# Rebalancing the end of the graph loop and the first head across engines: final normalisation moved to GpSimd, mask products drained earlier, casts and the layer-3 mask brought forward

A Trainium2 kernel in raw Bass, reviewed for correctness before it was run.

## The reference

~~~python
import numpy as np
import jax
import jax.numpy as jnp
def _softmax(x, axis=-1):
    return jax.nn.softmax(x, axis=axis)
def _gelu(x):
    return jax.nn.gelu(x, approximate=True)
def _silu(x):
    return jax.nn.silu(x)
def _sigmoid(x):
    return jax.nn.sigmoid(x)
def _layernorm(x, axis=-1, eps=1e-05):
    m = jnp.mean(x, axis=axis, keepdims=True)
    v = jnp.var(x, axis=axis, keepdims=True)
    return (x - m) / jnp.sqrt(v + eps)
def _scatter_add(tgt, idx, src, axis=0):
    return tgt.at[idx].add(src)
def _segment_sum(src, seg, n):
    return jax.ops.segment_sum(src, seg, n)
kernel_name = 'mk_adj_resnorm_d4_adj_r2_b7a286'
def setup_inputs(seed: int=0):
    np.random.seed(seed)
    _w = jnp.asarray
    def _rec_inputs():
        import jax
        import jax.numpy as jnp
        _gk = jax.random.key(seed)
        x = -0.0002928 + 1 * jax.random.normal(jax.random.fold_in(_gk, 1), (8, 1024, 128), jnp.float32)
        _a = jax.random.bernoulli(jax.random.fold_in(_gk, 2), 0.015625, (8, 1024, 1024))
        adj = _a.astype(jnp.int32)
        return (x, adj)
    x, adj = _rec_inputs()
    def _L0_gnn_setup():
        import jax, jax.numpy as jnp
        import numpy as np
        LEAKY_SLOPE = 0.2
        MASK_VAL = -9000000000000000.0
        key = jax.random.key(seed)
        k1, k2, k3 = jax.random.split(key, 3)
        B, N, D = (256, 64, 128)
        hidden = jax.random.normal(k1, (B, N, D), dtype=jnp.float32)
        adj = jax.random.randint(k2, (B, N, N), 0, 5)
        a = jax.random.normal(k3, (4, D), dtype=jnp.float32) * 0.1
        return {'hidden': hidden, 'adj': adj, 'a': a}
    _L0_gnn_all = _L0_gnn_setup()
    _L0_gnn_in = {k: v for k, v in _L0_gnn_all.items() if k in ('a',)}
    del _L0_gnn_all
    def _L1_gnn_setup():
        import jax, jax.numpy as jnp
        import numpy as np
        B, N, D = (128, 50, 128)
        NEG = -9000000000000000.0
        LEAKY_SLOPE = 0.2
        key = jax.random.key(seed)
        ks = jax.random.split(key, 6)
        hidden = jax.random.normal(ks[0], (B, N, D), dtype=jnp.float32)
        adj = jax.random.randint(ks[1], (B, N, N), 0, 5)
        a_0 = jax.random.normal(ks[2], (D, 1), dtype=jnp.float32) * 0.05
        a_1 = jax.random.normal(ks[3], (D, 1), dtype=jnp.float32) * 0.05
        a_2 = jax.random.normal(ks[4], (D, 1), dtype=jnp.float32) * 0.05
        a_3 = jax.random.normal(ks[5], (D, 1), dtype=jnp.float32) * 0.05
        return {'hidden': hidden, 'adj': adj, 'a_0': a_0, 'a_1': a_1, 'a_2': a_2, 'a_3': a_3}
    _L1_gnn_all = _L1_gnn_setup()
    _L1_gnn_in = {k: v for k, v in _L1_gnn_all.items() if k in ('a_0', 'a_1', 'a_2', 'a_3')}
    del _L1_gnn_all
    def _L2_gnn_setup():
        import jax, jax.numpy as jnp
        import numpy as np
        B, L, IN = (16, 512, 128)
        H, C = (4, 32)
        key = jax.random.key(seed)
        k1, k2, k3, k4, k5, k6 = jax.random.split(key, 6)
        x = jax.random.normal(k1, (B, L, IN), dtype=jnp.float32)
        adj = jax.random.randint(k2, (B, L, L), 0, 2, dtype=jnp.int32)
        s_w = (6.0 / (IN + H * C)) ** 0.5
        W = jax.random.uniform(k3, (H * C, IN), jnp.float32, -s_w, s_w)
        b = jnp.zeros((H * C,), jnp.float32)
        s_a = (6.0 / (1 + C)) ** 0.5
        att_src = jax.random.uniform(k4, (1, H, C), jnp.float32, -s_a, s_a)
        att_dst = jax.random.uniform(k5, (1, H, C), jnp.float32, -s_a, s_a)
        return {'x': x, 'adj': adj, 'W': W, 'b': b, 'att_src': att_src, 'att_dst': att_dst}
    _L2_gnn_all = _L2_gnn_setup()
    _L2_gnn_in = {k: v for k, v in _L2_gnn_all.items() if k in ('W', 'b', 'att_src', 'att_dst')}
    del _L2_gnn_all
    def _L3_gnn_setup():
        import jax, jax.numpy as jnp
        import numpy as np
        B, N = (4, 1024)
        IN_F, OUT_F, H = (128, 128, 8)
        HD = OUT_F // H
        ALPHA = 0.2
        TIME_DECAY = 0.1
        key = jax.random.key(seed)
        k1, k2, k3, k4, k5 = jax.random.split(key, 5)
        node_features = jax.random.normal(k1, (B, N, IN_F), dtype=jnp.float32)
        adj_matrix = jax.random.randint(k2, (B, N, N), 0, 2, dtype=jnp.int32)
        time_matrix = jax.random.uniform(k3, (B, N, N), dtype=jnp.float32)
        def xavier(k, shape, fan_in, fan_out):
            bound = 1.414 * np.sqrt(6.0 / (fan_in + fan_out))
            return jax.random.uniform(k, shape, minval=-bound, maxval=bound, dtype=jnp.float32)
        W = xavier(k4, (H, IN_F, HD), IN_F, HD)
        a = xavier(k5, (H, 2 * HD, 1), 2 * HD, 1)
        return {'node_features': node_features, 'adj_matrix': adj_matrix, 'time_matrix': time_matrix, 'W': W, 'a': a}
    _L3_gnn_all = _L3_gnn_setup()
    _L3_gnn_in = {k: v for k, v in _L3_gnn_all.items() if k in ('W', 'a')}
    del _L3_gnn_all
    return {'x': x, 'adj': adj, 'L0_gnn_a': _L0_gnn_in['a'], 'L1_gnn_a_0': _L1_gnn_in['a_0'], 'L1_gnn_a_1': _L1_gnn_in['a_1'], 'L1_gnn_a_2': _L1_gnn_in['a_2'], 'L1_gnn_a_3': _L1_gnn_in['a_3'], 'L2_gnn_W': _L2_gnn_in['W'], 'L2_gnn_b': _L2_gnn_in['b'], 'L2_gnn_att_src': _L2_gnn_in['att_src'], 'L2_gnn_att_dst': _L2_gnn_in['att_dst'], 'L3_gnn_W': _L3_gnn_in['W'], 'L3_gnn_a': _L3_gnn_in['a']}
def reference(x, adj, L0_gnn_a, L1_gnn_a_0, L1_gnn_a_1, L1_gnn_a_2, L1_gnn_a_3, L2_gnn_W, L2_gnn_b, L2_gnn_att_src, L2_gnn_att_dst, L3_gnn_W, L3_gnn_a):
    import jax
    import jax.numpy as jnp
    def _L0_gnn_ref(hidden, adj, a):
        import jax, jax.numpy as jnp
        import numpy as np
        LEAKY_SLOPE = 0.2
        MASK_VAL = -9000000000000000.0
        e = jnp.einsum('kd,bid,bjd->kbij', a, hidden, hidden)
        e = jnp.where(e >= 0, e, LEAKY_SLOPE * e)
        mask = jnp.full(e.shape[1:], MASK_VAL, dtype=e.dtype)
        alpha = jnp.where(adj == 1, e[0], mask)
        alpha = jnp.where(adj == 2, e[1], alpha)
        alpha = jnp.where(adj == 3, e[2], alpha)
        alpha = jnp.where(adj == 4, e[3], alpha)
        alpha = jax.nn.softmax(alpha, axis=-1)
        return jnp.matmul(alpha, hidden)
    def _L1_gnn_ref(hidden, adj, a_0, a_1, a_2, a_3):
        import jax, jax.numpy as jnp
        import numpy as np
        B, N, D = (128, 50, 128)
        NEG = -9000000000000000.0
        LEAKY_SLOPE = 0.2
        A = jnp.concatenate([a_0, a_1, a_2, a_3], axis=1)
        e = jnp.einsum('bid,bjd,dk->bkij', hidden, hidden, A)
        e = jax.nn.leaky_relu(e, negative_slope=LEAKY_SLOPE)
        scores = jnp.full_like(e[:, 0], NEG)
        scores = jnp.where(adj == 1, e[:, 0], scores)
        scores = jnp.where(adj == 2, e[:, 1], scores)
        scores = jnp.where(adj == 3, e[:, 2], scores)
        scores = jnp.where(adj == 4, e[:, 3], scores)
        attn = jax.nn.softmax(scores, axis=-1)
        return jnp.einsum('bij,bjd->bid', attn, hidden)
    def _L2_gnn_ref(x, adj, W, b, att_src, att_dst):
        import jax, jax.numpy as jnp
        import numpy as np
        B, L, IN = (16, 512, 128)
        H, C = (4, 32)
        Bx, Lx, _ = x.shape
        Hh, Cc = (att_src.shape[1], att_src.shape[2])
        xp = (x @ W.T + b).reshape(Bx, Lx, Hh, Cc)
        a_src = jnp.einsum('blhc,hc->bhl', xp, att_src[0])
        a_dst = jnp.einsum('blhc,hc->bhl', xp, att_dst[0])
        scores = jax.nn.leaky_relu(a_src[:, :, None, :] + a_dst[:, :, :, None], negative_slope=0.2)
        eye = jnp.eye(Lx, dtype=bool)
        mask = jnp.where((adj > 0) | eye, 0.0, -jnp.inf)
        alpha = jax.nn.softmax(scores + mask[:, None, :, :], axis=-1)
        out = jnp.einsum('bhij,bjhc->bihc', alpha, xp)
        return out.reshape(Bx, Lx, Hh * Cc)
    def _L3_gnn_ref(node_features, adj_matrix, time_matrix, W, a):
        import jax, jax.numpy as jnp
        import numpy as np
        B, N = (4, 1024)
        IN_F, OUT_F, H = (128, 128, 8)
        HD = OUT_F // H
        ALPHA = 0.2
        TIME_DECAY = 0.1
        current_time = jnp.max(time_matrix)
        time_weights = jnp.exp(-TIME_DECAY * (current_time - time_matrix))
        h = jnp.einsum('bni,hio->bhno', node_features, W)
        a_src = a[:, :HD, 0]
        a_dst = a[:, HD:, 0]
        e_i = jnp.einsum('bhnd,hd->bhn', h, a_src)
        e_j = jnp.einsum('bhnd,hd->bhn', h, a_dst)
        e = e_i[:, :, :, None] + e_j[:, :, None, :]
        e = jax.nn.leaky_relu(e, negative_slope=ALPHA)
        e = e * time_weights[:, None, :, :]
        mask = adj_matrix[:, None, :, :] == 0
        e = jnp.where(mask, -jnp.inf, e)
        attention = jax.nn.softmax(e, axis=-1)
        out = jnp.einsum('bhij,bhjo->bhio', attention, h)
        out = jnp.transpose(out, (0, 2, 1, 3)).reshape(node_features.shape[0], node_features.shape[1], -1)
        return jax.nn.elu(out)
    x = _layernorm(x + _L0_gnn_ref(x, adj, L0_gnn_a), axis=-1)
    x = _layernorm(x + _L1_gnn_ref(x, adj, L1_gnn_a_0, L1_gnn_a_1, L1_gnn_a_2, L1_gnn_a_3), axis=-1)
    x = _layernorm(x + _L2_gnn_ref(x, adj, L2_gnn_W, L2_gnn_b, L2_gnn_att_src, L2_gnn_att_dst), axis=-1)
    x = _layernorm(x + _L3_gnn_ref(x, adj, adj, L3_gnn_W, L3_gnn_a), axis=-1)
    return x
_drawn_inputs = setup_inputs
def setup_inputs(seed=0):
    import zlib
    import numpy as np
    out = dict(_drawn_inputs(seed))
    spreads = {'L2_gnn_b': (0.0, 0.1)}
    factors = {}
    for name, (base, spread) in spreads.items():
        noise = np.random.default_rng([zlib.crc32(name.encode()), seed]).standard_normal(out[name].shape)
        drawn = base * np.exp(spread * noise) if base else spread * noise
        out[name] = jnp.asarray(drawn.astype(out[name].dtype))
    for name, factor in factors.items():
        out[name] = (out[name] * factor).astype(out[name].dtype)
    return out
~~~

## The kernel before

This version passed the check below.

Parts that the change does not touch are left out, as marked.

~~~python
import concourse.bass as bass
from concourse import mybir
from concourse.alu_op_type import AluOpType as ALU
from contextlib import ExitStack
F32 = mybir.dt.float32
BF16 = mybir.dt.bfloat16
I32 = mybir.dt.int32
ACT = mybir.ActivationFunctionType
AX = mybir.AxisListType
B, N, D = 8, 1024, 128
T = N // 128
HALF = N // 2
SLOPE = 0.2
DECAY = 0.1
EPS = 1e-5
BIG = 4.5e16
STEEP = 1e30
NP = 3
SCANNED = 2
CODED = 3
CREDIT = 1
class Steps:
# ... lines 23 to 26 left out
        self.n += 1
    def carry(self):
        self.eng.sem_inc(self.sem, 1)
        self.n += 1
    def wait(self):
        self.eng.wait_ge(self.sem, self.base + self.n)
class Heads:
    def __init__(self, layer, heads):
        self.layer, self.H, self.C = layer, heads, D // heads
        self.W = self.C + 1
        self.QCOL = D + heads
        self.cols = D + 2 * heads
L2, L3 = Heads(2, 4), Heads(3, 8)
CT = 2
CHUNKS = T // CT
MV_BEFORE = 3
MV_BETWEEN = 2
STEPPED = 6
def is_head(h, n):
    return isinstance(h, int) and h == n
def is_last(h, H):
    return isinstance(h, int) and h == H - 1
class AttentionSems:
    def __init__(self, sem, l):
        self.t_ready = sem(f"t_ready_{l}")
        self.xt_done = sem(f"xt_done_{l}")
        self.at_done = sem(f"at_done_{l}")
        self.s_ready = sem(f"s_ready_{l}")
        self.lift_done = sem(f"lift_done_{l}")
        self.e_done = sem(f"e_done_{l}")
        self.nm_ready = sem(f"nm_ready_{l}")
# ... lines 58 to 134 left out
def build(nc, x, adj, a0, a10, a11, a12, a13, w2, b2, src2, dst2, w3, a3, out):
    ctx = ExitStack()
    with ctx:
        def sb(name, shape, dt=F32):
            return ctx.enter_context(nc.sbuf_tensor(name, shape, dt))
        def sem(name):
            return ctx.enter_context(nc.semaphore(name))
# ... lines 142 to 170 left out
        X = [sb("X0", [128, T, D]), sb("X1", [128, T, D]), sb("y_out", [128, T, D])]
        xT = sb("xT", [128, N])
        aT = sb("aT", [128, N])
        G = sb("G", [128, 2, T, N], BF16)
        scratch = G[:, :, :, :].rearrange("p a t n -> p (a t n)").bitcast(F32)
        E = [scratch[:, 0:N], scratch[:, N:2 * N]]
        P = [scratch[:, 2 * N:3 * N], scratch[:, 3 * N:4 * N]]
        PT = [scratch[:, 4 * N:5 * N], scratch[:, 5 * N:6 * N]]
        EK = scratch[:, 6 * N:7 * N]
        NK = scratch[:, 7 * N:7 * N + HALF].bitcast(BF16)
# ... lines 181 to 187 left out
        Z = sb("Z", [128, T, D])
# ... lines 189 to 192 left out
        XP = sb("XP", [128, T, 144])
# ... lines 194 to 196 left out
        QB = [sb("QB0", [128, N]), sb("QB1", [128, N])]
# ... lines 198 to 204 left out
        R = sb("R", [128, T, 8])
# ... lines 206 to 209 left out
        ZT, PX, PM = (parts_f[:, k * N:(k + 1) * N] for k in range(3))
        VG = UVf[:, 0:T * L3.W].rearrange("p (t c) -> p t c", t=T)
# ... lines 212 to 216 left out
        O = UVf[:, 0:N].rearrange("p (t c) -> p t c", t=T)
        OE = UVf[:, N:2 * N].rearrange("p (t c) -> p t c", t=T)
        rd = sb("rd", [128, T * 8])
        bank = [ctx.enter_context(nc.psum_tensor(f"bank{i}", [128, 2, HALF], F32)) for i in range(4)]
        SP = [bank[0][:, :, :].rearrange("p a n -> p (a n)"), bank[1][:, :, :].rearrange("p a n -> p (a n)")]
        PTP = bank[2][:, :, :].rearrange("p a n -> p (a n)")
# ... lines 223 to 225 left out
        OP = [bank[2][:, 0, :], bank[2][:, 1, :]]
        Q3 = bank[3][:, :, :].rearrange("p a n -> p (a n)")
        def views(L):
            W, H = L.W, L.H
# ... lines 230 to 246 left out
        scan_sq = sem("scan_sq")
        flag_steps = sem("flag_steps")
        flag_rep = sem("flag_rep")
        x_loaded = sem("x_loaded")
        x0_ready = sem("x0_ready")
        code_done = sem("code_done")
        neg_done = sem("neg_done")
        others_done = sem("others_done")
        rden_done = sem("rden_done")
        resid_done = sem("resid_done")
        stats_done = sem("stats_done")
        mv_done = sem("mv_done")
        ct_ready = sem("ct_ready")
        ct_evac = sem("ct_evac")
        out_stored = sem("out_stored")
        out_room = sem("out_room")
        wait_taken = sem("wait_taken")
        dve_steps = sem("dve_steps")
        DVE_PER = 256
        s01 = [AttentionSems(sem, l) for l in range(2)]
        s23 = {l: HeadsSems(sem, l) for l in (2, 3)}
        kind = KindSems(sem, "kinds")
        gen = GeneralSems(sem, 3)
        block = ctx.enter_context(nc.Block())
        x_v = x.rearrange("b (t p) d -> b p t d", p=128)
        out_v = out.rearrange("b (t p) d -> b p t d", p=128)
        adj_v = adj.rearrange("b (t p) n -> b p t n", p=128)
        n_weight_dmas = 13
        n_att_dmas = 24
        def combine(eng, L, b, h):
            s, H, C, W = s23[L.layer], L.H, L.C, L.W
# ... lines 278 to 283 left out
            eng.wait_ge(s.o_evac, 2 * (H * b + h) + 2)
            eng.tensor_tensor(own, own, tth[:, :, W:2 * W], ALU.subtract).then_inc(s.combined, 1)
            eng.wait_ge(s.combined, 3 * n + 1)
            eng.tensor_tensor(own, own, R[:, :, bass.ds(h, 1)].to_broadcast([128, T, W]), ALU.mult)\
               .then_inc(s.combined, 1)
            eng.wait_ge(s.combined, 3 * n + 2)
            eng.tensor_tensor(own, own, tth[:, :, 0:W], ALU.add).then_inc(s.combined, 1)
        @block.sync
        def _(sp):
# ... lines 293 to 315 left out
            def load_x(b, g):
                sp.wait_ge(x0_ready, b + CREDIT)
                sp.sem_inc(wait_taken, 1)
                sp.dma_start(x_in[:, :, :], x_v[g]).then_inc(x_loaded, 16)
            def load_chunk(b, g, c):
                sp.wait_ge(code_done, T * b + CT * (c - 1) + CODED)
                sp.sem_inc(wait_taken, 1)
                sp.dma_start(adj_in[:, c % 2, :, :], adj_v[g, :, CT * c:CT * c + CT, :]).then_inc(adj_loaded[c % 2], 16)
            def rest(b, g, general):
                for c in range(2, CHUNKS):
                    load_chunk(b, g, c)
                if general:
                    for i in range(T):
                        if i == 0:
                            sp.wait_ge(gen.q_evac, L3.H * g + CREDIT)
                            sp.sem_inc(wait_taken, 1)
                            sp.wait_ge(s23[2].x_done, T * (b + 1))
                        else:
                            sp.wait_ge(gen.row_less, T * g + i)
                        sp.sem_inc(wait_taken, 1)
                        sp.dma_start(adj_row, adj_v[g, :, i, :]).then_inc(gen.row_loaded, 16)
            def graphs(base, general):
# ... lines 338 to 347 left out
            with sp.If(general != 0):
                with sp.Fori(0, B) as g:
                    for c in range(CHUNKS):
                        sp.wait_ge(scan_max, CHUNKS * g + c - 1 + SCANNED)
                        sp.sem_inc(wait_taken, 1)
                        sp.dma_start(adj_in[:, c % 2, :, :], adj_v[g, :, CT * c:CT * c + CT, :])\
                          .then_inc(scan_loaded[c % 2], 16)
                sp.wait_ge(scan_max, CHUNKS * B + SCANNED)
                load_x(B, 0)
                load_chunk(B, 0, 0)
                load_chunk(B, 0, 1)
                graphs(B, True)
            with sp.Else():
                sp.nop()
            sp.nop()
        @block.gpsimd
        def _(pool):
            pool.sem_inc(scan_max, SCANNED)
            pool.sem_inc(code_done, CODED)
            for s in (x0_ready, s23[3].t_ready, s23[3].x_done,
                      gen.q_evac, out_room, s23[2].o_ready, s23[3].o_ready):
                pool.sem_inc(s, CREDIT)
            pool.memset(att[2][:, :], 0.0).then_inc(att_zero, 1)
            pool.memset(att[3][:, :], 0.0).then_inc(att_zero, 1)
            pool.memset(identf[:, :], 0.0).then_inc(const_done, 1)
            pool.memset(identb[:, :], 0.0).then_inc(const_done, 1)
            pool.memset(ones[:, :], 1.0).then_inc(const_done, 1)
            pool.memset(neg_half[:, :], -0.5).then_inc(const_done, 1)
            pool.memset(exponent[:, :], -0.5).then_inc(const_done, 1)
            pool.memset(sel[:, :, :], 0.0).then_inc(const_done, 1)
            pool.memset(q_parts[:, :], 0.0).then_inc(const_done, 1)
            pool.wait_ge(const_done, 7)
            for n in range(NP):
                pool.affine_select(out=sel[:, :, :], in_=sel[:, :, :], compare_op=ALU.not_equal, fill=1.0,
                                   base=-32 * n, pattern=[[-1, 9], [0, 128]], channel_multiplier=1)\
                    .then_inc(sel_done, 1)
# ... lines 384 to 387 left out
            def inverse_root(s, want, c0, c1):
                pool.wait_ge(s.var_ready, want)
                pool.tensor_tensor(rstd[:, c0:c1], vare[:, c0:c1], exponent[:, c0:c1], ALU.pow)\
                    .then_inc(s.rstd_ready, 1)
            def copy_x(b):
                pool.wait_ge(x_loaded, 16 * (b + 1))
                pool.wait_ge(s23[3].t_ready, 2 * b + CREDIT)
                pool.sem_inc(wait_taken, 1)
                pool.tensor_copy(X[0][:, :, :], x_in[:, :, :]).then_inc(x0_ready, 1)
            def combine_heads(L, b):
                with pool.Fori(0, L.H - 1) as h:
                    combine(pool, L, b, h)
                    pool.wait_ge(s23[L.layer].combined, 3 * ((L.H - 1) * b + h + 1))
                    pool.sem_inc(wait_taken, 1)
            def graph(b, g, last, general):
                for l in range(2):
                    for i in range(T):
                        inverse_root(s01[l], T * b + i + 1, i, i + 1)
                combine_heads(L2, b)
                for hf in range(2):
                    inverse_root(s23[2], 2 * b + hf + 1, T // 2 * hf, T // 2 * (hf + 1))
                if not last:
                    copy_x(b + 1)
                if not general:
                    combine_heads(L3, b)
                for hf in range(2):
                    inverse_root(s23[3], 2 * b + hf + 1, T // 2 * hf, T // 2 * (hf + 1))
                pool.wait_ge(s23[3].x_done, T * (b + 1) + CREDIT)
                pool.dma_start(out_v[g], X[2][:, :, :]).then_inc(out_stored, 16)
                pool.wait_ge(out_stored, 16 * (b + 1))
                pool.sem_inc(out_room, 1)
            def graphs(base, general):
                copy_x(base)
                with pool.Fori(0, B - 1) as g:
                    graph(base + g, g, False, general)
                graph(base + B - 1, B - 1, True, general)
            graphs(0, False)
            pool.wait_ge(flag_steps, 5)
            general = pool.value_load(flag[0:1, 0:1], min_val=0, max_val=1)
            with pool.If(general != 0):
                graphs(B, True)
            with pool.Else():
                pool.nop()
            pool.nop()
        @block.scalar
        def _(act):
            act.wait_ge(const_done, 7)
            act.wait_ge(weights_in, 16 * n_weight_dmas)
            def codes(b, tiles):
                for j in tiles:
                    act.wait_ge(ct_ready, T * b + j + 1)
                    act.activation(codeT[:, j, :], ct_ps[j % 2], ACT.Copy).then_inc(ct_evac, 1)
            def transposed(s, want, hf):
                act.wait_ge(s.t_ready, want)
# ... lines 442 to 479 left out
            def heads_layer(L, b, g, general):
# ... lines 481 to 484 left out
                def exponentials():
# ... lines 486 to 488 left out
                    act.activation(R[:, :, 0:H], R[:, :, 0:H], ACT.Exp, scale=SLOPE - 1.0).then_inc(s.ac_done, 1)
                def cast(n, k):
                    act.wait_ge(s.uv_done if n == 0 else s.res1, 2 * b + 2 - k)
                    whole = uv[:, :, :, k, :] if n == 0 else rs[:, :, :, k * W:(k + 1) * W]
                    act.activation(pc[:, :, :, n, k * W:(k + 1) * W], whole, ACT.Copy)\
                       .then_inc(s.cast1 if n == 0 else s.cast2, 1)
                def query_high():
                    act.wait_ge(s.qr_ready, b + 1)
                    act.activation(q_parts[0:H, :], PTP[0:H, :], ACT.Copy).then_inc(s.q_hi, 1)
                def query_middle():
                    act.wait_ge(s.q_res, b + 1)
                    act.activation(q_mid[0:H, :], q_res[0:H, :], ACT.Copy).then_inc(s.q_mid, 1)
                    act.activation(q_parts[32:32 + H, :], q_res[0:H, :], ACT.Copy).then_inc(s.q_mid, 1)
                def steps(h, par, tiles):
                    for j in tiles:
                        act.activation(G[:, par, j, :], SP[par], ACT.Relu, scale=STEEP,
                                       bias=kbig[:, j, h:h + 1]).then_inc(s.relu_done, 1)
                def body(h, par):
                    act.wait_ge(s.qb_ready, (H + 1) * b + h + 1)
                    if is_head(h, 0):
                        act.wait_ge(s.kbig_done, b + 1)
                        steps(h, par, range(1))
                        for n in range(2):
                            cast(n, 1)
                            cast(n, 0)
                        steps(h, par, range(1, 4))
                        query_high()
                        steps(h, par, range(4, T))
                    elif is_head(h, 1):
                        steps(h, par, range(2))
                        query_middle()
                        steps(h, par, range(2, T))
                    else:
                        act.wait_ge(s.o_ready, 2 * (H * b + h - 1) + CREDIT)
                        steps(h, par, range(STEPPED))
                if l == 3 and general:
                    exponentials()
                    query_high()
                    query_middle()
                    for n in range(2):
# ... lines 529 to 536 left out
                if l == 2 and not general:
                    act.wait_ge(s.o_ready, 2 * (H * b + H - 1) + CREDIT)
                    act.activation(squares, code[:, :, :].rearrange("p t n -> p (t n)"), ACT.Square,
                                   bias=neg_half[:, 0:1], accum_out=ksq[:, bass.ds(g, 1)]).then_inc(scan_sq, 1)
# ... lines 541 to 545 left out
            def general_weights(b, g):
# ... lines 547 to 551 left out
                with act.Fori(0, L3.H) as h:
                    n = L3.H * g + h
                    act.wait_ge(gen.q_ready, n + 1)
                    act.activation(QB[0][:, :], SP[0], ACT.Copy).then_inc(gen.q_evac, 1)
                    for j in range(T):
                        act.wait_ge(gen.z_done, T * n + j + 1)
# ... lines 558 to 575 left out
        def _(dve):
# ... lines 577 to 589 left out
            def further_kinds(l, g, i):
                s, n = kind, 3 * (T * (2 * g + l) + i)
                for k in range(3):
                    dve.tensor_scalar(NK, code[:, i, :], float(k + 2), -BIG, ALU.not_equal, ALU.mult)\
                       .then_inc(s.kind_mask, 1)
                    dve.tensor_scalar(aK, xT[:, 128 * i:128 * i + 128], a01[:, 4 * l + k + 1:4 * l + k + 2], None,
                                      ALU.mult).then_inc(s.kind_mask, 1)
                    dve.wait_ge(s.kind_lift, n + k + 1)
                    dve.tensor_tensor(EK, SP[i % 2], EK, ALU.add).then_inc(s.kind_sum, 1)
# ... lines 599 to 602 left out
                dve.wait_ge(s.kind_mask, 7 * (T * (2 * g + l) + i + 1))
                dve.sem_inc(wait_taken, 1)
            def code_tile(b, i):
                c = i // CT
# ... lines 607 to 612 left out
            def mask_tile(b, j, st):
                dve.wait_ge(ct_evac, T * b + j + 1)
                dve.tensor_scalar(mask[:, j, :], codeT[:, j, :], 0.0, None, ALU.is_gt).then_inc(others_done, 1)
                dve.wait_ge(others_done, T * b + j + 1)
                own = mask[:, j, 128 * j:128 * j + 128]
                dve.tensor_tensor(own, own, identb[:, :], ALU.max).then_inc(s23[2].mask_done, 1)
            def attention(l, b, g, general, st):
                s = s01[l]
# ... lines 621 to 625 left out
                        dve.tensor_scalar(aT[:, half], xT[:, half], a01[:, 4:5], None, ALU.mult)\
                           .then_inc(s.at_done, 1)
                def row_max(i):
                    dve.wait_ge(s.lift_done, T * b + i + 1)
                    dve.sem_inc(wait_taken, 1)
                    dve.tensor_tensor_reduce(out=E[i % 2], in0=SP[i % 2], in1=E[i % 2], scale=1.0, scalar=-3e38,
                                             op0=ALU.add, op1=ALU.max, accum_out=rmax[:, i:i + 1])\
                       .then_inc(s.e_done, 1)
                    dve.wait_ge(s.e_done, T * b + i + 1)
                    if general:
                        dve.sem_inc(wait_taken, 1)
                        further_kinds(l, g, i)
                    dve.tensor_scalar(nmax[:, i:i + 1], rmax[:, i:i + 1], -1.0, None, ALU.mult)\
                       .then_inc(s.nm_ready, 1)
                def finish(i):
                    dve.wait_ge(s.pv_ready, T * b + i + 1)
                    dve.wait_ge(s.p_ready, T * b + i + 1)
                    m = T * (2 * b + l) + i + 1
                    dve.reciprocal(rden[:, i:i + 1], den[:, i:i + 1]).then_inc(rden_done, 1)
                    dve.wait_ge(rden_done, m)
                    dve.scalar_tensor_tensor(Z[:, i, :], ps_one[i % 2][:, 0:D], rden[:, i:i + 1],
                                             src[:, i, :], ALU.mult, ALU.add).then_inc(resid_done, 1)
                    dve.wait_ge(resid_done, m)
                    dve.bn_stats(stats[:, i, :], Z[:, i, :]).then_inc(stats_done, 1)
                    dve.wait_ge(stats_done, m)
                    dve.sem_inc(wait_taken, 1)
                    dve.bn_aggr(mv[:, i, :], stats[:, i, :]).then_inc(mv_done, 1)
                    dve.wait_ge(mv_done, m)
                    dve.tensor_scalar(vare[:, i:i + 1], mv[:, i, 1:2], EPS, None, ALU.add).then_inc(s.var_ready, 1)
                def normal(i):
                    dve.wait_ge(s.rstd_ready, T * b + i + 1)
                    dve.tensor_scalar(dst[:, i, :], Z[:, i, :], mv[:, i, 0:1], rstd[:, i:i + 1],
                                      ALU.subtract, ALU.mult).then_inc(s.x_done, 1)
                if l == 0:
                    code_tile(b, 0)
# ... lines 661 to 683 left out
            def general_heads(b, g, sums):
                s = s23[3]
                dve.wait_ge(s.mv_evac, T * (b + 1))
                dve.wait_ge(s.mask_done, T * (b + 1))
                for i in range(T):
                    dve.wait_ge(gen.row_loaded, 16 * (T * g + i + 1))
                    if i >= 1:
                        dve.wait_ge(gen.tw_done, T * g + i)
                    dve.tensor_scalar(ZT, adj_row, glob[:, 1:2], None, ALU.subtract).then_inc(gen.row_less, 1)
                    dve.wait_ge(gen.tw_ready, T * g + i + 1)
                    dve.tensor_copy(twT[:, :, 128 * i:128 * i + 128], PTP.rearrange("p (t n) -> p t n", t=T))\
                       .then_inc(gen.tw_evac, 1)
                dve.wait_ge(gen.tw_evac, T * (g + 1))
                dve.sem_inc(wait_taken, 1)
                with dve.Fori(0, L3.H) as h:
                    n = L3.H * g + h
                    dve.memset(VG[:, :, L3.C:L3.W], 1.0).then_inc(gen.values, 1)
                    dve.tensor_copy(VG[:, :, 0:L3.C], XP[:, :, bass.ds(L3.C * h, L3.C)]).then_inc(gen.values, 1)
                    dve.wait_ge(gen.q_evac, n + 1 + CREDIT)
                    dve.tensor_reduce(q_most[:, :], QB[0][:, :], AX.X, ALU.max).then_inc(gen.q_max, 1)
                    dve.wait_ge(gen.q_max, n + 1)
                    dve.tensor_scalar(neg_most[:, :], q_most[:, :], Mb[:, bass.ds(h, 1)], 0.0, ALU.add, ALU.max)\
                       .then_inc(gen.shift, 1)
                    dve.wait_ge(gen.shift, 2 * n + 1)
                    dve.tensor_scalar(neg_most[:, :], neg_most[:, :], -1.0, None, ALU.mult).then_inc(gen.shift, 1)
                    dve.wait_ge(gen.shift, 2 * n + 2)
                    for j in range(T):
# ... lines 711 to 713 left out
                        dve.wait_ge(gen.z_sum, m + 1)
                        dve.scalar_tensor_tensor(ZT, PM, SLOPE, PM, ALU.mult, ALU.max).then_inc(gen.z_leaky, 1)
                        dve.wait_ge(gen.z_leaky, m + 1)
                        dve.tensor_tensor(ZT, ZT, twT[:, j, :], ALU.mult).then_inc(gen.z_done, 1)
                        dve.wait_ge(gen.p_exp, m + 1)
                        dve.tensor_tensor(PM, PX, mask[:, j, :], ALU.mult).then_inc(gen.p_done, 1)
                        dve.wait_ge(gen.mm_done, m + 1)
                        part = PTP[:, 0:T * 32].rearrange("p (t c) -> p t c", t=T)[:, :, 0:L3.W]
                        whole = sums[:, :, bass.ds(h, 1), :].rearrange("p t h c -> p t (h c)")
                        if j == 0:
                            dve.tensor_copy(whole, part).then_inc(gen.acc_done, 1)
                        else:
                            dve.tensor_tensor(whole, whole, part, ALU.add).then_inc(gen.acc_done, 1)
                        dve.wait_ge(gen.acc_done, m + 1)
                    dve.sem_inc(wait_taken, 1)
            def heads_layer(L, b, g, general, st):
                s, H, C, W, l = s23[L.layer], L.H, L.C, L.W, L.layer
                uv, rs, pc, mvv, tt = views(L)
                src, dst = X[l - 2], X[l - 1]
                if l == 3:
                    for j in range(T):
                        own = slice(0, N) if general else slice(128 * j, 128 * j + 128)
                        dve.tensor_scalar(mask[:, j, own], codeT[:, j, own], 0.0, None, ALU.not_equal)\
                           .then_inc(s.mask_done, 1)
                kq = XP[:, :, D:D + 2 * H]
                key = XP[:, :, D:D + H]
                qry = XP[:, :, D + H:D + 2 * H]
                def projected(hf):
                    dve.wait_ge(s.pj_ready, 2 * b + hf + 1)
                    own = XP[:, 4 * hf:4 * hf + 4, 0:D]
                    ps = SP[hf][:, HALF:N].rearrange("p (t c) -> p t c", t=4)
                    if l == 2:
                        dve.tensor_tensor(own, ps, bias2[:, 0:D].unsqueeze(1).to_broadcast([128, 4, D]), ALU.add)\
                           .then_inc(s.xp_done, 1)
                    else:
                        dve.tensor_copy(own, ps).then_inc(s.xp_done, 1)
                projected(0)
                kq_ps = OP[0][:, 0:T * 2 * H].rearrange("p (t c) -> p t c", t=T)
                dve.wait_ge(s.kq_ready, b + 1)
# ... lines 753 to 771 left out
                else:
                    st.done(dve.tensor_scalar(kneg[:, :, 0:H], key, -1.0, None, ALU.mult))
                    dve.tensor_scalar(kbig[:, :, 0:H], key, STEEP, None, ALU.mult).then_inc(s.kbig_done, 1)
                dve.wait_ge(s.mb_ready, 2 * b + 2)
                st.done(dve.tensor_copy(Mb[:, 0:H], OP[1][:, 256:256 + H]))
# ... lines 777 to 780 left out
                st.wait()
                dve.tensor_scalar(R[:, :, 0:H], R[:, :, 0:H], 0.0, None, ALU.max).then_inc(s.shift_done, 1)
                projected(1)
                dve.wait_ge(s.xp_done, 2 * b + 2)
# ... lines 785 to 789 left out
                def residue(k):
                    dve.wait_ge(s.uv_done, 2 * b + 2 - k)
                    dve.wait_ge(s.cast1, 2 * b + 2 - k)
                    dve.tensor_tensor(rs[:, :, :, k * W:(k + 1) * W], uv[:, :, :, k, :],
                                      pc[:, :, :, 0, k * W:(k + 1) * W], ALU.subtract).then_inc(s.res1, 1)
                def last_part(k):
                    dve.wait_ge(s.res1, 2 * b + 2 - k)
                    dve.wait_ge(s.cast2, 2 * b + 2 - k)
                    dve.tensor_tensor(pc[:, :, :, 2, k * W:(k + 1) * W], rs[:, :, :, k * W:(k + 1) * W],
                                      pc[:, :, :, 1, k * W:(k + 1) * W], ALU.subtract).then_inc(s.parts_done, 1)
                def query_rest():
                    dve.wait_ge(s.qr_ready, b + 1)
                    dve.wait_ge(s.q_hi, b + 1)
                    dve.tensor_tensor(q_res[0:H, :], PTP[0:H, :], q_parts[0:H, :], ALU.subtract).then_inc(s.q_res, 1)
                def query_last():
                    dve.wait_ge(s.q_res, b + 1)
                    dve.wait_ge(s.q_mid, 2 * b + 2)
                    dve.tensor_tensor(q_parts[64:64 + H, :], q_res[0:H, :], q_mid[0:H, :], ALU.subtract)\
                       .then_inc(s.q_split, 1)
                def mask_sums(i):
                    dve.wait_ge(s.mv_ready, T * b + i + 1)
                    dve.tensor_copy(mvv[:, i, :, :], ps_proj[i % 2][:, 0:H * W].rearrange("p (h c) -> p h c", h=H))\
                       .then_inc(s.mv_evac, 1)
                def take(h, q):
                    dve.wait_ge(s.o_ready, 2 * (H * b + h) + q + 1 + CREDIT)
                    dve.tensor_copy(tt[:, 4 * q:4 * q + 4, h:h + 1, :].rearrange("p i h k -> p i (h k)"),
                                    OP[q][:, 0:8 * W].rearrange("p (i k) -> p i k", i=4)).then_inc(s.o_evac, 1)
                RELUS = 2 * T + STEPPED * (H - 2)
# ... lines 818 to 821 left out
                        n = 2 * T + STEPPED * (h - 2) + j + 1
                    dve.wait_ge(s.relu_done, RELUS * b + n)
                    dve.tensor_tensor(G[:, par, j, :], G[:, par, j, :], mask[:, j, :], ALU.min)\
                       .then_inc(s.g_ready, 1)
                def own_step(h, par, j):
                    dve.wait_ge(s.q3_ready, (H - 2) * b + h - 1)
                    dve.scalar_tensor_tensor(G[:, par, j, :], Q3, kneg[:, j, h:h + 1], mask[:, j, :],
                                             ALU.is_gt, ALU.mult).then_inc(s.g_ready, 1)
                def body(h, par):
                    if is_head(h, 0):
                        for step in (products, residue, last_part):
                            step(1)
                            step(0)
                        for j in range(4):
                            cut(h, par, j)
                        query_rest()
                        for j in range(4, T):
                            cut(h, par, j)
                        for i in range(MV_BEFORE):
                            mask_sums(i)
                    elif is_head(h, 1):
                        for j in range(4):
                            cut(h, par, j)
                        query_last()
                        for j in range(4, T):
                            cut(h, par, j)
                        for q in range(2):
                            take(h - 1, q)
                        for i in range(MV_BEFORE, MV_BEFORE + MV_BETWEEN):
                            mask_sums(i)
                    else:
                        if is_head(h, 2):
                            for j in range(STEPPED):
                                cut(h, par, j)
                            for i in range(MV_BEFORE + MV_BETWEEN, T):
                                mask_sums(i)
                        else:
                            dve.wait_ge(s.o_ready, 2 * (H * b + h - 1) + CREDIT)
                        for j in range(STEPPED, T):
                            own_step(h, par, j)
# ... lines 862 to 864 left out
                        for q in range(2):
                            take(h - 1, q)
                    dve.sem_inc(wait_taken, 1)
                def fast():
                    dve.sem_inc(wait_taken, 1)
                    each_head(dve, H, body)
                def last_combined(hf):
# ... lines 872 to 898 left out
                def outputs(hf):
# ... lines 900 to 909 left out
                    if l == 3:
                        dve.tensor_scalar(OE[:, half, :], O[:, half, :], 0.0, None, ALU.min).then_inc(s.neg_out, 1)
                        st.done(dve.tensor_scalar(O[:, half, :], O[:, half, :], 0.0, -1.0, ALU.max, ALU.add))
                def statistics(hf):
# ... lines 914 to 918 left out
                        st.wait()
                    st.done(dve.tensor_tensor(Z[:, half, :], O[:, half, :], src[:, half, :], ALU.add))
                    st.wait()
                    for i in range(4 * hf, 4 * hf + 4):
                        m = dve.bn_stats(stats[:, i, :], Z[:, i, :])
                    st.done(m)
                    st.wait()
                    st.carry()
                    for i in range(4 * hf, 4 * hf + 4):
                        m = dve.bn_aggr(mv[:, i, :], stats[:, i, :])
                    st.done(m)
                    st.wait()
                    dve.tensor_scalar(vare[:, half], mv[:, half, 1], EPS, None, ALU.add).then_inc(s.var_ready, 1)
                def normal(hf):
                    dve.wait_ge(s.rstd_ready, 2 * b + hf + 1)
                    if l == 3:
                        dve.wait_ge(out_room, b + CREDIT)
                    for i in range(4 * hf, 4 * hf + 4):
                        dve.tensor_scalar(dst[:, i, :], Z[:, i, :], mv[:, i, 0:1], rstd[:, i:i + 1],
                                          ALU.subtract, ALU.mult).then_inc(s.x_done, 1)
                outputs(0)
                statistics(0)
                outputs(1)
                normal(0)
                statistics(1)
                normal(1)
            def graphs(base, general):
                with dve.Fori(0, B) as g:
                    b = base + g if base else g
                    st = Steps(dve, dve_steps, DVE_PER * b)
                    attention(0, b, g, general, st)
                    attention(1, b, g, general, st)
                    heads_layer(L2, b, g, general, st)
                    heads_layer(L3, b, g, general, st)
                    dve.sem_inc(dve_steps, DVE_PER - st.n)
            def most(k, values):
                n = 5 * k
                dve.tensor_reduce(stat[:, k:k + 1], values, AX.X, ALU.max).then_inc(flag_steps, 1)
                dve.wait_ge(flag_steps, n + 1)
                dve.tensor_copy(srep[:, k, :], stat[:, k:k + 1].to_broadcast([128, 128])).then_inc(flag_steps, 1)
                dve.wait_ge(flag_rep, k + 1)
# ... lines 960 to 964 left out
            dve.wait_ge(flag_steps, 3)
            dve.tensor_scalar(glob[:, 0:1], glob[:, 0:1], T * N * 0.25, None, ALU.is_gt).then_inc(flag_steps, 1)
            dve.wait_ge(flag_steps, 4)
            dve.tensor_copy(flag[:, :], glob[:, 0:1]).then_inc(flag_steps, 1)
            dve.wait_ge(flag_steps, 5)
            general = dve.value_load(flag[0:1, 0:1], min_val=0, max_val=1)
            with dve.If(general != 0):
# ... lines 972 to 979 left out
                dve.wait_ge(flag_steps, 8)
                dve.sem_inc(wait_taken, 1)
                graphs(B, True)
            with dve.Else():
# ... lines 984 to 986 left out
        def _(pe):
# ... lines 988 to 1013 left out
            def general_heads(b, g):
                pe.wait_ge(s23[3].q_mid, 2 * b + 2)
                pe.wait_ge(s23[3].q_split, b + 1)
                for i in range(T):
                    pe.wait_ge(gen.tw_done, T * g + i + 1)
# ... lines 1019 to 1023 left out
                with pe.Fori(0, L3.H) as h:
                    n = L3.H * g + h
                    pe.wait_ge(gen.q_evac, n + CREDIT)
                    for c in range(2):
                        mm = pe.matmul(SP[0][:, c * HALF:(c + 1) * HALF],
# ... lines 1029 to 1031 left out
                    for j in range(T):
# ... lines 1033 to 1037 left out
                        mm.then_inc(gen.mm_done, 1)
                pe.wait_ge(gen.q_evac, L3.H * (g + 1) + CREDIT)
            def codes(b, tiles):
                for j in tiles:
                    if j < 2:
                        pe.wait_ge(s01[0].x_done, T * b + T - 1 + j)
                        if j == 0:
                            pe.wait_ge(code_done, T * b + T + CODED)
# ... lines 1046 to 1057 left out
            def attention(l, b, g, general):
                s = s01[l]
                src = X[l]
                if l == 0:
                    pe.wait_ge(x0_ready, b + 1 + CREDIT)
                for hf in range(2):
                    transposes(s, src, b, hf, s01[0].x_done if l == 1 else None)
# ... lines 1065 to 1106 left out
            def heads_layer(L, b, g, general):
# ... lines 1108 to 1148 left out
                def mask_products(tiles):
                    for i in tiles:
                        if i == 0:
                            pe.wait_ge(s.parts_done, 2 * b + 1)
                            pe.wait_ge(s.mask_done, T * (b + 1))
                        if i >= 2:
                            pe.wait_ge(s.mv_evac, T * b + i - 1)
# ... lines 1156 to 1222 left out
_INS = ["x", "adj", "L0_gnn_a", "L1_gnn_a_0", "L1_gnn_a_1", "L1_gnn_a_2", "L1_gnn_a_3", "L2_gnn_W", "L2_gnn_b",
        "L2_gnn_att_src", "L2_gnn_att_dst", "L3_gnn_W", "L3_gnn_a"]
def kernel(**inputs):
# ... lines 1226 to 1231 left out
    for name in _INS:
        a = _np.ascontiguousarray(inputs[name])
        arrays[f"in_{name}_dram"] = a
        args.append(nc.dram_tensor(f"in_{name}_dram", a.shape, _mybir.dt.from_np(a.dtype), kind="ExternalInput").ap())
    out = nc.dram_tensor("out_dram", (B, N, D), F32, kind="ExternalOutput").ap()
# ... lines 1237 to 1240 left out
~~~

## The change

The change shortens the Vector engine's critical path. The final layer norm of layer 3 runs on GpSimd, which already computes `rstd` and stores the result, so the Vector engine can start the next graph at once and `out_room` is no longer needed. Mask products are evacuated between the cuts of head 0, with `MV_BEFORE` raised to 5, so that the TensorE gets further before the first head's outputs. ScalarE takes the first bf16 casts before it waits for the query broadcast, and the layer-3 mask is built at the end of layer 2, ahead of its outputs.

~~~diff
--- before.py
+++ after.py
@@ -38,9 +38,9 @@
         self.cols = D + 2 * heads
 L2, L3 = Heads(2, 4), Heads(3, 8)
 CT = 2
 CHUNKS = T // CT
-MV_BEFORE = 3
+MV_BEFORE = 5
 MV_BETWEEN = 2
 STEPPED = 6
 def is_head(h, n):
     return isinstance(h, int) and h == n
@@ -258,9 +258,8 @@
         mv_done = sem("mv_done")
         ct_ready = sem("ct_ready")
         ct_evac = sem("ct_evac")
         out_stored = sem("out_stored")
-        out_room = sem("out_room")
         wait_taken = sem("wait_taken")
         dve_steps = sem("dve_steps")
         DVE_PER = 256
         s01 = [AttentionSems(sem, l) for l in range(2)]
@@ -364,9 +363,9 @@
         def _(pool):
             pool.sem_inc(scan_max, SCANNED)
             pool.sem_inc(code_done, CODED)
             for s in (x0_ready, s23[3].t_ready, s23[3].x_done,
-                      gen.q_evac, out_room, s23[2].o_ready, s23[3].o_ready):
+                      gen.q_evac, s23[2].o_ready, s23[3].o_ready):
                 pool.sem_inc(s, CREDIT)
             pool.memset(att[2][:, :], 0.0).then_inc(att_zero, 1)
             pool.memset(att[3][:, :], 0.0).then_inc(att_zero, 1)
             pool.memset(identf[:, :], 0.0).then_inc(const_done, 1)
@@ -411,12 +410,15 @@
                 if not general:
                     combine_heads(L3, b)
                 for hf in range(2):
                     inverse_root(s23[3], 2 * b + hf + 1, T // 2 * hf, T // 2 * (hf + 1))
+                    pool.wait_ge(s23[3].rstd_ready, 2 * b + hf + 1)
+                    for i in range(4 * hf, 4 * hf + 4):
+                        pool.tensor_scalar(X[2][:, i, :], Z[:, i, :], mv[:, i, 0:1], rstd[:, i:i + 1],
+                                           ALU.subtract, ALU.mult).then_inc(s23[3].x_done, 1)
                 pool.wait_ge(s23[3].x_done, T * (b + 1) + CREDIT)
                 pool.dma_start(out_v[g], X[2][:, :, :]).then_inc(out_stored, 16)
                 pool.wait_ge(out_stored, 16 * (b + 1))
-                pool.sem_inc(out_room, 1)
             def graphs(base, general):
                 copy_x(base)
                 with pool.Fori(0, B - 1) as g:
                     graph(base + g, g, False, general)
@@ -503,15 +505,17 @@
                     for j in tiles:
                         act.activation(G[:, par, j, :], SP[par], ACT.Relu, scale=STEEP,
                                        bias=kbig[:, j, h:h + 1]).then_inc(s.relu_done, 1)
                 def body(h, par):
+                    if is_head(h, 0):
+                        cast(0, 1)
+                        cast(0, 0)
                     act.wait_ge(s.qb_ready, (H + 1) * b + h + 1)
                     if is_head(h, 0):
                         act.wait_ge(s.kbig_done, b + 1)
                         steps(h, par, range(1))
-                        for n in range(2):
-                            cast(n, 1)
-                            cast(n, 0)
+                        cast(1, 1)
+                        cast(1, 0)
                         steps(h, par, range(1, 4))
                         query_high()
                         steps(h, par, range(4, T))
                     elif is_head(h, 1):
@@ -637,8 +641,10 @@
                         further_kinds(l, g, i)
                     dve.tensor_scalar(nmax[:, i:i + 1], rmax[:, i:i + 1], -1.0, None, ALU.mult)\
                        .then_inc(s.nm_ready, 1)
                 def finish(i):
+                    if l == 0 and i == 0:
+                        dve.wait_ge(s23[3].x_done, T * b + CREDIT)
                     dve.wait_ge(s.pv_ready, T * b + i + 1)
                     dve.wait_ge(s.p_ready, T * b + i + 1)
                     m = T * (2 * b + l) + i + 1
                     dve.reciprocal(rden[:, i:i + 1], den[:, i:i + 1]).then_inc(rden_done, 1)
@@ -729,13 +735,8 @@
             def heads_layer(L, b, g, general, st):
                 s, H, C, W, l = s23[L.layer], L.H, L.C, L.W, L.layer
                 uv, rs, pc, mvv, tt = views(L)
                 src, dst = X[l - 2], X[l - 1]
-                if l == 3:
-                    for j in range(T):
-                        own = slice(0, N) if general else slice(128 * j, 128 * j + 128)
-                        dve.tensor_scalar(mask[:, j, own], codeT[:, j, own], 0.0, None, ALU.not_equal)\
-                           .then_inc(s.mask_done, 1)
                 kq = XP[:, :, D:D + 2 * H]
                 key = XP[:, :, D:D + H]
                 qry = XP[:, :, D + H:D + 2 * H]
                 def projected(hf):
@@ -833,13 +834,13 @@
                             step(1)
                             step(0)
                         for j in range(4):
                             cut(h, par, j)
+                        mask_sums(0)
                         query_rest()
                         for j in range(4, T):
+                            mask_sums(j - 3)
                             cut(h, par, j)
-                        for i in range(MV_BEFORE):
-                            mask_sums(i)
                     elif is_head(h, 1):
                         for j in range(4):
                             cut(h, par, j)
                         query_last()
@@ -930,19 +931,26 @@
                     st.wait()
                     dve.tensor_scalar(vare[:, half], mv[:, half, 1], EPS, None, ALU.add).then_inc(s.var_ready, 1)
                 def normal(hf):
                     dve.wait_ge(s.rstd_ready, 2 * b + hf + 1)
-                    if l == 3:
-                        dve.wait_ge(out_room, b + CREDIT)
                     for i in range(4 * hf, 4 * hf + 4):
                         dve.tensor_scalar(dst[:, i, :], Z[:, i, :], mv[:, i, 0:1], rstd[:, i:i + 1],
                                           ALU.subtract, ALU.mult).then_inc(s.x_done, 1)
+                def next_mask():
+                    for j in range(T):
+                        own = slice(0, N) if general else slice(128 * j, 128 * j + 128)
+                        dve.tensor_scalar(mask[:, j, own], codeT[:, j, own], 0.0, None, ALU.not_equal)\
+                           .then_inc(s23[3].mask_done, 1)
+                if l == 2:
+                    next_mask()
                 outputs(0)
                 statistics(0)
                 outputs(1)
-                normal(0)
+                if l == 2:
+                    normal(0)
                 statistics(1)
-                normal(1)
+                if l == 2:
+                    normal(1)
             def graphs(base, general):
                 with dve.Fori(0, B) as g:
                     b = base + g if base else g
                     st = Steps(dve, dve_steps, DVE_PER * b)
~~~

## The check

The check is the build for the chip, then a run in the instruction-level simulator with its race detector on. The run must end, and the outputs must be finite and agree with the reference within bounds. The ways it can end:

A. it passes
B. a data race: two accesses to the same memory (SBUF, PSUM or DRAM) that nothing orders, a PSUM bank conflict among them
C. a semaphore race: a wait that different increments can meet, or an increment or clear that is not ordered with a wait and can change what the wait sees
D. deadlock or hang: instructions wait on each other for ever, whether the build finds the cycle, the simulator stops, or the run times out
E. NaN or inf turns up in an output or on the way
F. wrong values: finite, but they differ from the reference by more than the check allows
G. a read of memory that was never written or still holds another tile's data, or an access out of bounds
H. the build refuses the kernel: no space, an operand or instruction that the hardware rules do not allow, or a check of the builder such as low-precision accumulation
I. the chip stops the program with an error

## The review, before the run

**Z, mv, rstd and vare, now read by GpSimd (highest risk).**
- The Vector engine writes `Z` and `mv`, passes `st.wait()`, then writes `vare` with `var_ready`. GpSimd waits for that in `inverse_root`, then for its own `rstd_ready` at `2 * b + hf + 1`. The read-after-write is ordered.
- While GpSimd normalises half 0, `statistics(1)` writes tiles 4 to 7 only, so the regions are disjoint.
- The Vector engine no longer stalls at the end of layer 3 and can enter graph b+1 early. Its first writes to `Z`, `mv` and `vare` are in `finish(0)` of layer 0. These now follow `dve.wait_ge(s23[3].x_done, T * b + CREDIT)`.
- Count: credit 1 plus 2×4 increments per graph. Before graph b the value is 8b+1, exactly the wait. At b=0 the credit meets it; in the general phase b starts at 8 and the wait is 65.
- `rstd` is rewritten only by GpSimd, after its `x_done` wait at 8(b+1)+1.

**X[2].** GpSimd is now writer and store issuer. It waits for all eight normalisations before `dma_start`, and for `out_stored` at 16(b+1) before the next trip. `out_room` is therefore redundant, and every visible use is gone. The loop body now ends in a bare wait, where other loops put `sem_inc(wait_taken, 1)`. TensorE's `general_heads` also ends on a bare wait, so this looks legal.

**Other users of `s23[3].x_done`.** The last increments follow `var_ready` of half 1, the Vector engine's last layer-3 operation. The semaphore still implies that the Vector engine has finished.

**Mask overwritten at the end of layer 2.**
- TensorE reads `mask` only in `mask_products`. `mask_sums(0..7)` have all waited for `mv_ready` by head 2, before `next_mask()`.
- Later output products read `G`, not `mask`. The Vector engine's own mask reads precede in program order.
- `codeT` is complete, since every `mask_tile` waited for `ct_evac`.
- `s23[3].mask_done` still gains 8 per graph. The `st.wait()` calls that follow cover the later Vector reads.

**mask_sums schedule.** Head 0 takes tile 0, then `j - 3` for j=4..7, giving 1 to 4. Head 1 takes 5 and 6, head 2 takes 7. That is eight evacuations in order, matching 5+2+1.

TensorE needs `mv_evac >= T*b+i-1` for i≥2, so product 4 needs three evacuations. The Vector engine reaches `mask_sums(2)` before cut 5, so there is no cycle if products 0 to 4 precede head 0's outputs.

That TensorE order is hidden. The old code shows that the TensorE work behind `qr_ready` must precede product 2. `MV_BEFORE`, and the old pairing of `take(0)` with sums 3 and 4, imply that the products come before the outputs. If TensorE waited for `q_res` before product 0, moving `mask_sums(0)` ahead of `query_rest()` would deadlock. Products 0 and 1 need only `parts_done` and `mask_done` in the visible lines. This is the place that deserves the least trust.

**ScalarE casts.** `cast(0, k)` waits for `uv_done`. `products` depends on projections, key and shift work, none of which needs relu step 0, so no cycle forms. The old readers of `pc` finished before the Vector engine took the previous layer's outputs, hence before `uv_done`. `cast(1, k)` still waits for `res1`.

**PSUM.** `mask_sums` alternates `ps_proj[i % 2]` under the same `mv_ready`/`mv_evac` handshake. `Q3` is still used only after all eight sums. GpSimd's new operands are all SBUF, as the Trainium skill's "PSUM — Partial Sum Buffer" requires.

**Build and numerics.** The GpSimd `tensor_scalar` has the same fp32 operands and two fp32 [128,1] scalars as the old Vector call. Arithmetic is unchanged and every tile of `X[2]` is written before the store.

Chances: A 77%, B 6%, C 2%, D 8%, E 0.5%, F 2%, G 1%, H 3%, I 0.5%.

Forecast: A

## The result

The version failed with a data race.

~~~text
RaceCondition: Single-core race (core 0)
WRITE(mask) without proper synchronization with prior op READ(mask) which is DVE instruction #262, but this WRITE is only synchronized with DVE instructions through #259.
Prior Instruction I-3135 : DVE TensorTensor wait:S[relu_done_2]>=R[DVE_tmp_3132] out=[dt.bfloat16@G_set+8192:[[16384, 128], [1, 1024]]] in=[dt.bfloat16@G_set+8192:[[16384, 128], [1, 1024]], dt.bfloat16@mask_set:[[8192, 128], [1, 1024]]] op=AluOpType.min  update:S[g_ready_2]++1
Current Instruction I-3167 : DVE TensorScalarPtr out=[dt.bfloat16@mask_set:[[8192, 128], [1, 128]]] in=[dt.bfloat16@codeT_set:[[8192, 128], [1, 128]], 0] op0=AluOpType.not_equal reverse0=False op1=AluOpType.bypass reverse1=False apply_transpose=False is_tensor_scalar_addr=False is_scalar_tensor_tensor=False is_tensor_tensor_scan=False negate_second_output=False  update:S[mask_done_3]++1
~~~

## The repair

A later version passed the same check. Against the failing version:

~~~diff
--- before.py
+++ after.py
@@ -406,18 +406,19 @@
                 for hf in range(2):
                     inverse_root(s23[2], 2 * b + hf + 1, T // 2 * hf, T // 2 * (hf + 1))
                 if not last:
                     copy_x(b + 1)
                 if not general:
                     combine_heads(L3, b)
                 for hf in range(2):
                     inverse_root(s23[3], 2 * b + hf + 1, T // 2 * hf, T // 2 * (hf + 1))
                     pool.wait_ge(s23[3].rstd_ready, 2 * b + hf + 1)
+                    pool.sem_inc(wait_taken, 1)
                     for i in range(4 * hf, 4 * hf + 4):
                         pool.tensor_scalar(X[2][:, i, :], Z[:, i, :], mv[:, i, 0:1], rstd[:, i:i + 1],
                                            ALU.subtract, ALU.mult).then_inc(s23[3].x_done, 1)
                 pool.wait_ge(s23[3].x_done, T * (b + 1) + CREDIT)
                 pool.dma_start(out_v[g], X[2][:, :, :]).then_inc(out_stored, 16)
                 pool.wait_ge(out_stored, 16 * (b + 1))
             def graphs(base, general):
                 copy_x(base)
                 with pool.Fori(0, B - 1) as g:
@@ -930,18 +931,19 @@
                     st.done(m)
                     st.wait()
                     dve.tensor_scalar(vare[:, half], mv[:, half, 1], EPS, None, ALU.add).then_inc(s.var_ready, 1)
                 def normal(hf):
                     dve.wait_ge(s.rstd_ready, 2 * b + hf + 1)
                     for i in range(4 * hf, 4 * hf + 4):
                         dve.tensor_scalar(dst[:, i, :], Z[:, i, :], mv[:, i, 0:1], rstd[:, i:i + 1],
                                           ALU.subtract, ALU.mult).then_inc(s.x_done, 1)
                 def next_mask():
+                    dve.wait_ge(s.g_ready, T * H * (b + 1))
                     for j in range(T):
                         own = slice(0, N) if general else slice(128 * j, 128 * j + 128)
                         dve.tensor_scalar(mask[:, j, own], codeT[:, j, own], 0.0, None, ALU.not_equal)\
                            .then_inc(s23[3].mask_done, 1)
                 if l == 2:
                     next_mask()
                 outputs(0)
                 statistics(0)
                 outputs(1)
~~~

## Which parts matter

Each of these was run through the same check:

- only the part of the repair at lines 415 to 415 (from `for i in range(4 * hf, 4 * hf + 4):`) of the failing version: failed with a data race, as before
- only the part of the repair at lines 939 to 939 (from `for j in range(T):`) of the failing version: passed the check

## Why

The fault is the place where `next_mask()` is called. The change moved the layer-3 rewrite of `mask` from the start of `heads_layer` for layer 3 to a point in layer 2 just before `outputs(0)`. It put no wait in front of the first write.

The last readers of `mask` in layer 2 are the Vector engine's own instructions. `cut` issues `dve.tensor_tensor(G[:, par, j, :], G[:, par, j, :], mask[:, j, :], ALU.min)`, and `own_step` reads `mask[:, j, :]` too. Both announce completion only through `g_ready`. The race detector wants the overwrite ordered after that completion by a semaphore, even on the same engine.

The message fits the last head:
- The prior instruction reads `mask` at offset 0, so j=0. Its G operand is at +8192, half of the 16384-element row, so it is in the second parity half.
- Head 1's j=0 cut would be in that half if parity alternates by head, but `take(1, q)` during head 2 already waits for head 1's outputs. That leaves head 3.
- In head 3's body the last printed wait is `take(h - 1, q)`, which waits for the outputs of head 2. That proves nothing about head 3's mask reads.
- The body issues two own steps (j=6, 7) first. If the omitted lines then start the six cuts that `RELUS` implies, the j=0 cut is the third mask reader of that body. "Through #259" against "#262" agrees, with #260 and #261 as the own steps. This numbering is inferred.

The write reported is `mask[:, 0, 0:128]` from `codeT`, the first instruction of `next_mask`.

In the earlier version the same write came after `normal(1)` of layer 2. That waits for `rstd_ready`, which GpSimd raises only after `var_ready`, raised by a Vector instruction later than all the cuts. The chain covered every mask read. The move put the write ahead of it.

The repair that counts is `dve.wait_ge(s.g_ready, T * H * (b + 1))` at the head of `next_mask`. Heads 0 and 1 each raise `g_ready` 8 times. Heads 2 and 3 raise it 6 times from cuts and twice from own steps. That is 32 per graph, equal to T·H = 8·4, so the wait is met only when every cut and own step has completed. Alone it passed the check. It supplies the missing order between read and overwrite, so for the checker's model it is a cure.

The other repair line, `pool.sem_inc(wait_taken, 1)` on GpSimd, has nothing to do with this fault. Alone, the run failed as before, and the check passes without it.

The evidence does not settle what the omitted lines around the end of the head loop contain. It does show that no wait executed before the write reaches #262.

## On a chip

Probably only the checker objects: the Trainium skill pages "TensorE: Matmul & The Clock Gate" and "VectorE: DVE Perf Modes" describe a strict-FIFO Vector queue, in which a next instruction that is not held may start before the pipeline has emptied, and by the printed order other Vector instructions stand between the read and the overwrite. The measured same-engine hazard there is a read after a write, not a write after a read, so nothing shown proves harm or safety on a chip.

## The review in hindsight

The step that went wrong is "The Vector engine's own mask reads precede in program order." It assumed that program order on one engine is enough for the race detector.

The kernel hints otherwise, though its examples are uses of data just written. `mask_tile` waits on its own engine with `dve.wait_ge(others_done, T * b + j + 1)` before it touches the same tile again, and `finish` waits after almost every Vector instruction. A move of a same-engine write therefore had to be checked for the last wait before it.

That check was largely possible in the printed lines. The last wait shown before `next_mask()` is the one in `take(h - 1, q)`, which stops at head 2, while head 3 still reads `mask` in `own_step`. The old position had `normal(1)` and its `rstd_ready` wait in front of it.

A later remark, "The `st.wait()` calls that follow cover the later Vector reads", looked only at reads after the write, not at reads before it. The TensorE order was named as the least trusted place and B got 6%.

## What to carry to other kernels

When a write moves earlier in hand-synchronised code, find the last reader of its buffer on every engine, its own included, and name the semaphore wait that proves that reader complete. Program order on one engine did not satisfy the race detector here. A wait on an earlier head's results covered only instructions up to that head here, so count the increments of the readers' own semaphore and wait for the full total.
